# A change to a kernel

A Trainium2 kernel in raw Bass. Each change is traced through the code before it is run; then its result is given, and at the end why.

## The inputs

The reference program's inputs, by name, type and shape:

~~~text
L0_attn_x: float32 [2, 4096, 256]
L0_attn_W_el: float32 [256, 24]
L0_attn_b_el: float32 [24]
L0_attn_W_le: float32 [24, 256]
L0_attn_b_le: float32 [256]
L0_ffn_w1: float32 [256, 1024]
L0_ffn_b1: float32 [1024]
L0_ffn_w2: float32 [1024, 256]
L0_ffn_b2: float32 [256]
~~~

## The kernel

This version passes the check below. Parts that the changes do not touch are left out, as marked.

~~~python
import math
import struct
from contextlib import ExitStack
import concourse.bass as bass
from concourse import mybir
F32, F32R, BF16, U32 = mybir.dt.float32, mybir.dt.float32r, mybir.dt.bfloat16, mybir.dt.uint32
ALU = mybir.AluOpType
ACT = mybir.ActivationFunctionType
AX = mybir.AxisListType
P = 128
TOKENS, E, HID, LAT, SYN = 2 * 4096, 256, 1024, 24, 12
TILES = TOKENS // P
CT = 4
CTOK = CT * P
CHUNKS = TILES // CT
KB = E // P
MB = HID // P
HF = E // 2
HR = 4
BANK = 512
W1_PARTS = ((0, 2), (2, 4), (4, 6), (6, MB))
W1_LOADS = ((0, 2), (2, 4), (4, MB))
W2_PARTS = ((0, 2), (2, 4), (4, MB))
W2_LOADS = ((0, 4), (4, MB))
SCALES = (2, 4, 8, 16, 32)
NS = len(SCALES)
PREFIX = [s * s for s in SCALES]
FR = max(PREFIX) // E
FRE = FR * E // P
LN_EPS = 1e-5
SEG = 32
IDLE = 12
HALF = CT // 2
GTOK = HALF * P
HEAD = 1
GROUPS = 3
ROWS = GROUPS * SEG
LOOK = 4
LAST_PIECES = ((0, slice(0, CTOK)), (1, slice(0, GTOK)), (1, slice(GTOK, CTOK)))
SINE = [(-1.0) ** n / math.factorial(2 * n + 1) for n in range(8)]
PAIRS = len(SINE) // 2
COLS = 2 * KB
TOP_WORD = float(struct.unpack("<I", struct.pack("<f", 25.0))[0])
K_MASK = 0
K_CLOG = K_MASK + NS * FRE
K_NUM = K_CLOG + NS * FRE
K_INVN = K_NUM + FRE
K_C1 = K_INVN + NS
K_C2 = K_C1 + COLS
K_ODD = K_C2 + COLS
K_EVEN = K_ODD + PAIRS * COLS
K_WK = K_EVEN + PAIRS * COLS
K_END = K_WK + COLS
S_B1 = 0
S_BLE = S_B1 + MB
S_B2 = S_BLE + KB
S_WEL = S_B2 + KB
S_END = S_WEL + KB * LAT
def build(nc, x, xt, small, latent, w1, w2, ident, consts, basis, codes, out):
    ctx = ExitStack()
    with ctx:
        def sb(name, shape, dt):
            return ctx.enter_context(nc.sbuf_tensor(name, shape, dt))
        def ps(name, shape, dt):
            return ctx.enter_context(nc.psum_tensor(name, shape, dt))
        def sem(name):
            return ctx.enter_context(nc.semaphore(name))
        xt_sb = sb("xt_sb", [P, CHUNKS, KB, CTOK], F32)
        x_sb = [sb(f"x_sb{i}", [P, CT, E], F32) for i in range(2)]
        rows_sb = [sb(f"rows_sb{i}", [P, 2, CTOK], F32) for i in range(2)]
        xn0 = rows_sb[1][:, :, :].rearrange("p a (j e) -> p (a j) e", e=E)
        xc0 = rows_sb[0]
        xn = sb("xn", [P, KB, CTOK], F32)
        uv = sb("uv", [P, KB, CTOK], F32)
        xT_hi = [sb(f"xT_hi{i}", [P, KB, CTOK], F32R) for i in range(2)]
        xT_lo = [sb(f"xT_lo{i}", [P, KB, CTOK], F32R) for i in range(2)]
        uv_hi = sb("uv_hi", [P, KB, CTOK], F32R)
        uv_lo = sb("uv_lo", [P, KB, CTOK], F32R)
        h = [sb(f"h{i}", [P, CTOK], F32) for i in range(2)]
        h_hi = [sb(f"h_hi{i}", [P, CTOK], F32R) for i in range(HR)]
        h_lo = [sb(f"h_lo{i}", [P, CTOK], F32R) for i in range(HR)]
        late = xt_sb[:, CHUNKS - 4:CHUNKS, :, :].rearrange("p c k t -> p (c k t)")
        w1_f = late[:, 0:KB * HID].rearrange("p (k h) -> p k h", k=KB)
        w2_f = late[:, KB * HID:KB * HID + MB * E].rearrange("p (m e) -> p m e", m=MB)
        w1_hi = sb("w1_hi", [P, KB, HID], F32R)
        w1_lo = sb("w1_lo", [P, KB, HID], F32R)
        w2_hi = sb("w2_hi", [P, MB, E], F32R)
        w2_lo = sb("w2_lo", [P, MB, E], F32R)
        small_sb = sb("small_sb", [P, S_END], F32)
        latent_sb = sb("latent_sb", [LAT, 1 + E], F32)
        id_sb = sb("id_sb", [P, P], F32)
        con = sb("con", [P, K_END], F32)
        code_f = sb("code_f", [P, 2, P], F32)
        code = sb("code", [P, 2, P], BF16)
        bias = sb("bias", [P, KB], F32)
        wel_t = sb("wel_t", [P, 3, LAT], F32)
        basis_sb = sb("basis_sb", [P, KB, HF + E], F32)
        basis_w = sb("basis_w", [P, KB, E], F32)
        c_f = sb("c_f", [P, 2, HF], F32)
        c_hi = sb("c_hi", [P, 2, HF], F32R)
        c_lo = sb("c_lo", [P, 2, HF], F32R)
        cw = sb("cw", [P, KB, P], F32R)
        stats = sb("stats", [P, CT, 6], F32)
# ... lines 104 to 123 left out
        filt_w = sb("filt_w", [P, KB], F32)
        word = sb("word", [P, CTOK], BF16)
        rest = sb("rest", [LAT, CTOK], F32)
        cor = sb("cor", [ROWS, CTOK], BF16)
        le_t = sb("le_t", [LAT, 2, HF], F32)
        le_r1 = sb("le_r1", [LAT, 2, HF], F32)
        le_mid = sb("le_mid", [LAT, 2, HF], BF16)
        le3 = sb("le3", [ROWS, 2, HF], BF16)
        p_h = ps("p_h", [P, 2, BANK], F32)
        p_f = ps("p_f", [P, 2, BANK], F32)
        p_s = ps("p_s", [P, 2, BANK], F32)
        p_l = ps("p_l", [P, BANK], F32)
        p_g = ps("p_g", [P, BANK], F32)
# ... lines 137 to 168 left out
        rest_done, bits_done, checked = sem("rest_done"), sem("bits_done"), sem("checked")
        syn_done, cor_done, le_done = sem("syn_done"), sem("cor_done"), sem("le_done")
        ffn_added, sums_added, summed = sem("ffn_added"), sem("sums_added"), sem("summed")
        tail_down, tail_out = sem("tail_down"), sem("tail_out")
        link, pool_link = sem("link"), sem("pool_link")
        x_rows = x.rearrange("b s e -> (b s) e").rearrange("(p t) e -> p (t e)", p=P)
        rows_dram = nc.dram_tensor("rows_dram", (2, 2, P * CT), F32, kind="Internal").ap()
        CW = CT * E
        def nth(c, par):
            return 8 * (c + par)
        def all_to(c, par):
            return 8 * (c - par) + 16
        def half_tokens(part, g):
            return part[:, :, g * GTOK:(g + 1) * GTOK]
        def half_bank(g):
            return p_s[:, g, :].rearrange("p (k t) -> p k t", k=KB)
        def part_of(loads, m0):
            return [n for n, (a, b) in enumerate(loads) if a <= m0 < b][0]
        last_out = out[(CHUNKS - 1) * P:CHUNKS * P, :].rearrange("p (k t) -> p k t", k=KB)
        block = ctx.enter_context(nc.Block())
        @block.sync
        def _(sp):
            x0 = x_sb[0][:, :, :].rearrange("p j e -> p (j e)")
            for cols, arrived in ((slice(0, E), x_first[0]), (slice(E, HALF * E), x_first[1]),
                                  (slice(HALF * E, CW), x_in[0])):
                sp.dma_start(x0[:, cols], x_rows[:, cols]).then_inc(arrived, 16)
            def load_w1(n):
                cols = slice(W1_LOADS[n][0] * P, W1_LOADS[n][1] * P)
                sp.dma_start(w1_f[:, :, cols], w1[:, cols].rearrange("(k p) h -> p k h", p=P)).then_inc(w1_in[n], 16)
            def load_w2(n):
                m0, m1 = W2_LOADS[n]
                sp.dma_start(w2_f[:, m0:m1, :],
                             w2[m0 * P:m1 * P, :].rearrange("(m p) e -> p m e", p=P)).then_inc(w2_in[n], 16)
            def load_x(c):
                par = c % 2
                if c >= 2:
                    sp.wait_ge(stat_done, c)
                sp.dma_start(x_sb[par][:, :, :].rearrange("p j e -> p (j e)"),
                             x_rows[:, c * CW:(c + 1) * CW]).then_inc(x_in[par], 16)
            def load_xt(c):
                par = c % 2
                if c >= 2:
                    sp.wait_ge(xt_in[par], 8 * (c - par))
                if c == CHUNKS - 4:
                    sp.wait_ge(w1_ready, len(W1_PARTS))
                    sp.wait_ge(w2_ready, len(W2_PARTS))
                sp.dma_start(xt_sb[:, c, :, :].rearrange("p k t -> p (k t)"),
                             xt[c * P:(c + 1) * P, :]).then_inc(xt_in[par], 16)
            def spread_rows(c):
# ... lines 218 to 251 left out
            for c in range(1, CHUNKS - 1):
# ... lines 253 to 258 left out
                sp.dma_start(out[(c - 1) * P:c * P, :],
                             xt_sb[:, c - 1, :, :].rearrange("p k t -> p (k t)")).then_inc(stored, 16)
            sp.wait_ge(summed, KB * (CHUNKS - 1))
            sp.dma_start(out[(CHUNKS - 2) * P:(CHUNKS - 1) * P, :],
                         xt_sb[:, CHUNKS - 2, :, :].rearrange("p k t -> p (k t)")).then_inc(stored, 16)
            for n in (0, 2):
                k, tok = LAST_PIECES[n]
                sp.wait_ge(tail_out, n + 1)
                sp.dma_start(last_out[:, k, tok], xt_sb[:, CHUNKS - 1, k, tok]).then_inc(stored, 16)
            sp.wait_ge(stored, 16 * (CHUNKS - 1 + len(LAST_PIECES)))
        @block.gpsimd
        def _(pool):
# ... lines 271 to 277 left out
            def then(ins):
                links[0] += 1
                ins.then_inc(pool_link, 1)
                pool.wait_ge(pool_link, links[0])
            def inverse_root(step, par, tiles=slice(0, CT), mean=True):
                pool.wait_ge(stat_done, step + 1)
                nc.gpsimd.tensor_tensor(var_eps[:, tiles], mv[par][:, tiles, 1], eps[:, tiles],
                                        ALU.add).then_inc(veps_done, 1)
                if mean:
                    nc.gpsimd.tensor_copy(row_nums[par][:, 0, tiles], mv[par][:, tiles, 0]).then_inc(mean_done, 1)
                pool.wait_ge(veps_done, step + 1)
                nc.gpsimd.tensor_tensor(row_nums[par][:, 1, tiles], var_eps[:, tiles], minus_half[:, tiles],
                                        ALU.pow).then_inc(rstd_done, 1)
            def turn(c, first=False):
                if first:
                    pool.wait_ge(xc0_made, 1)
                else:
                    pool.wait_ge(scaled, c)
                    pool.wait_ge(u_lo, c)
                columns = xc0 if first else xn
                for k, op in enumerate((ALU.add, ALU.subtract)):
                    nc.gpsimd.tensor_tensor(uv[:, k, :], columns[:, 0, :], columns[:, 1, :], op).then_inc(turned, 1)
            for g in range(2):
                inverse_root(g, 0, slice(g * HALF, (g + 1) * HALF), mean=False)
            inverse_root(1 + HEAD, 1)
            pool.wait_ge(angle_made, 1)
# ... lines 304 to 310 left out
            nc.gpsimd.tensor_tensor(s4, s2, s2, ALU.mult)
            then(nc.gpsimd.tensor_tensor(quads[:], quads[:], even, ALU.add))
            by_two = quads[:].rearrange("p (n two) c -> p n two c", two=2)
            nc.gpsimd.tensor_tensor(weighted[:], t, con[:, K_WK:K_WK + COLS], ALU.mult)
            then(nc.gpsimd.tensor_tensor(halves2[:], by_two[:, :, 1, :], s2.unsqueeze(1).broadcast_to([P, 2, COLS]),
                                         ALU.mult))
            then(nc.gpsimd.tensor_tensor(halves2[:], halves2[:], by_two[:, :, 0, :], ALU.add))
            then(nc.gpsimd.tensor_tensor(series[:], halves2[:, 1, :], s4, ALU.mult))
            then(nc.gpsimd.tensor_tensor(series[:], series[:], halves2[:, 0, :], ALU.add))
            then(nc.gpsimd.tensor_tensor(series[:], series[:], weighted[:], ALU.mult))
            nc.gpsimd.tensor_tensor(filt_w[:], series[:, 0:KB], series[:, KB:2 * KB], ALU.mult).then_inc(filt_made, 1)
# ... lines 322 to 332 left out
        def _(act):
            act.wait_ge(pool_set, 2)
            nc.scalar.activation(early[:], eps[:], ACT.Gelu)
            def columns_hi(c, par):
                act.wait_ge(scaled, c)
                nc.scalar.copy(xT_hi[par][:, :, :], xn[:, :, :]).then_inc(t_hi, 1)
            def turned_hi(c, first=False):
                act.wait_ge(turned, KB * (c + 1))
                if not first:
                    act.wait_ge(wave_done, c)
                nc.scalar.copy(uv_hi[:, :, :], uv[:, :, :]).then_inc(u_hi, 1)
            def latents_rest(c, first=False):
                act.wait_ge(lat_done, c + 1)
                if not first:
                    act.wait_ge(bits_done, c)
                nc.scalar.mul(rest[:], p_l[SEG:SEG + LAT, :], -1.0).then_inc(rest_done, 1)
            def gelu(c, m, first=False):
                act.wait_ge(up_done, MB * c + m + 1)
                if not (first and m < 2):
                    act.wait_ge(h_lo_done, MB * c + m - 1)
                nc.scalar.activation(h[m % 2][:], p_h[:, m % 2, :], ACT.Gelu,
                                     bias=small_sb[:, S_B1 + m:S_B1 + m + 1]).then_inc(gelu_done, 1)
            def hidden_hi(c, m, first=False):
                act.wait_ge(gelu_done, MB * c + m + 1)
                if not (first and m < HR):
                    act.wait_ge(down_done, MB * c + m + 1 - HR)
                nc.scalar.copy(h_hi[m % HR][:], h[m % 2][:]).then_inc(h_hi_done, 1)
            def chunk(c, par):
                for m in range(MB):
                    gelu(c, m)
                    hidden_hi(c, m)
                    if m == 0:
                        latents_rest(c)
                    if m == 1:
                        turned_hi(c)
                    if m == 4:
                        columns_hi(c + 1, 1 - par)
            def first_branch_chunk(c, par):
                for m in range(MB):
                    gelu(c, m)
                    hidden_hi(c, m)
                    if m == 0:
                        latents_rest(c - 1, first=True)
                    if m == 2:
                        latents_rest(c)
                        turned_hi(c)
                    if m == 4:
                        columns_hi(c + 1, 1 - par)
            def last_chunk(c):
                for m in range(MB):
                    gelu(c, m)
                    hidden_hi(c, m)
                    if m == 0:
                        latents_rest(c)
                    if m == 1:
                        turned_hi(c)
                k, tok = LAST_PIECES[1]
                act.wait_ge(tail_out, 2)
                act.dma_start(last_out[:, k, tok], xt_sb[:, CHUNKS - 1, k, tok]).then_inc(stored, 16)
            def w1_part_hi(n):
                cols = slice(W1_PARTS[n][0] * P, W1_PARTS[n][1] * P)
                act.wait_ge(w1_in[part_of(W1_LOADS, W1_PARTS[n][0])], 16)
                nc.scalar.copy(w1_hi[:, :, cols], w1_f[:, :, cols]).then_inc(w1_hi_ready, 1)
            def w2_part_hi(n):
                m0, m1 = W2_PARTS[n]
                act.wait_ge(w2_in[part_of(W2_LOADS, m0)], 16)
                nc.scalar.copy(w2_hi[:, m0:m1, :], w2_f[:, m0:m1, :]).then_inc(w2_hi_ready, 1)
            w1_part_hi(0)
            for g in range(2):
# ... lines 402 to 419 left out
            for g in range(2):
                last = nc.scalar.copy(half_tokens(xc0, g), half_bank(g))
            last.then_inc(xc0_made, 1)
            gelu(0, 4, first=True)
            hidden_hi(0, 4, first=True)
# ... lines 425 to 435 left out
            for k in range(KB):
                nc.scalar.mul(basis_w[:, k, :], basis_sb[:, k, HF:HF + E], filt_w[:, k:k + 1]).then_inc(basis_wd, 1)
            gelu(0, 7, first=True)
            hidden_hi(0, 7, first=True)
# ... lines 440 to 460 left out
        def _(dve):
# ... lines 462 to 466 left out
            def then(ins):
                links[0] += 1
                ins.then_inc(link, 1)
                dve.wait_ge(link, links[0])
            def statistics(c, par):
                dve.wait_ge(x_in[par], all_to(c, par))
                for j in range(CT):
                    last = nc.vector.bn_stats(stats[:, j, :], x_sb[par][:, j, :])
                last.then_inc(stats_made, 1)
            def aggregate(par, tiles=range(CT)):
                for j in tiles:
                    last = nc.vector.bn_aggr(mv[par][:, j, :], stats[:, j, :])
                last.then_inc(stat_done, 1)
            def columns(c):
                return xt_sb[:, bass.ds(c, 1), :, :].rearrange("p c k t -> p (c k) t")
            def to_halves(numbers):
                return numbers.unsqueeze(1).broadcast_to([P, KB, CTOK])
            def centre(c, par):
                dve.wait_ge(xt_in[par], all_to(c, par))
                dve.wait_ge(rows_in[par], nth(c, par))
                if not (isinstance(c, int) and c == 1):
                    dve.wait_ge(turned, KB * c)
                    dve.wait_ge(t_hi, c - 1)
                nc.vector.tensor_tensor(xn[:, :, :], columns(c), to_halves(rows_sb[par][:, 0, :]),
                                        ALU.subtract).then_inc(centred, 1)
            def scale(c, par):
                dve.wait_ge(centred, c)
                nc.vector.tensor_tensor(xn[:, :, :], xn[:, :, :], to_halves(rows_sb[par][:, 1, :]),
                                        ALU.mult).then_inc(scaled, 1)
            def columns_lo(c, par):
                dve.wait_ge(t_hi, c)
                nc.vector.tensor_tensor(xT_lo[par][:, :, :], xn[:, :, :], xT_hi[par][:, :, :].bitcast(F32),
                                        ALU.subtract).then_inc(t_lo, 1)
            def turned_lo(c):
                dve.wait_ge(u_hi, c + 1)
                nc.vector.tensor_tensor(uv_lo[:, :, :], uv[:, :, :], uv_hi[:, :, :].bitcast(F32),
                                        ALU.subtract).then_inc(u_lo, 1)
            def hidden_lo(c, m):
                dve.wait_ge(h_hi_done, MB * c + m + 1)
                nc.vector.tensor_tensor(h_lo[m % HR][:], h[m % 2][:], h_hi[m % HR][:].bitcast(F32),
                                        ALU.subtract).then_inc(h_lo_done, 1)
            def take_bits(c, par):
                dve.wait_ge(rest_done, c + 1)
                nc.vector.scalar_tensor_tensor(out=word[SEG * par:SEG * par + LAT, :], in0=p_l[0:LAT, :],
                                               scalar=latent_sb[:, 0:1], in1=rest[:],
                                               op0=ALU.add, op1=ALU.is_gt).then_inc(bits_done, 1)
            def correct(c, gone=1):
                dve.wait_ge(checked, c + 1 + gone)
                nc.vector.tensor_scalar(cor[:], p_g[0:ROWS, :].bitcast(U32), TOP_WORD, None,
                                        ALU.is_gt).then_inc(cor_done, 1)
            def take_checks(c):
                dve.wait_ge(checked, c + 1)
                nc.vector.tensor_scalar(word[3 * SEG:3 * SEG + SYN, :], p_g[3 * SEG:3 * SEG + SYN, :], 0.5, None,
                                        ALU.is_gt).then_inc(syn_done, 1)
            def add_ffn(c):
                dve.wait_ge(down_done, MB * (c + 1))
                for k in range(KB):
                    xc = columns(c)[:, k, :]
                    nc.vector.scalar_tensor_tensor(out=xc, in0=p_f[:, k, :], scalar=bias[:, k:k + 1], in1=xc,
                                                   op0=ALU.add, op1=ALU.add).then_inc(ffn_added, 1)
            def add_sums(c):
                dve.wait_ge(le_done, c + 1)
                if not (isinstance(c, int) and c == CHUNKS - 1):
                    dve.wait_ge(ffn_added, KB * (c + 1))
                for k in range(KB):
                    xc = columns(c)[:, k, :]
                    nc.vector.tensor_tensor(xc, p_s[:, 0, :], xc, ALU.add).then_inc(sums_added, 1)
            def add_differences(c):
                dve.wait_ge(sums_added, KB * (c + 1))
                for k, op in ((0, ALU.add), (1, ALU.subtract)):
                    xc = columns(c)[:, k, :]
                    nc.vector.tensor_tensor(xc, xc, p_s[:, 1, :], op).then_inc(summed, 1)
            def chunk(c, par):
                b = c - 1
                statistics(c + 1, 1 - par)
                add_ffn(b)
                dve.wait_ge(stats_made, c + HEAD + 2)
                hidden_lo(c, 0)
                aggregate(1 - par)
                take_bits(c, par)
                hidden_lo(c, 1)
                turned_lo(c)
                hidden_lo(c, 2)
                correct(b)
                take_checks(c)
                hidden_lo(c, 3)
                centre(c + 1, 1 - par)
                scale(c + 1, 1 - par)
                hidden_lo(c, 4)
                add_sums(b)
                columns_lo(c + 1, 1 - par)
                hidden_lo(c, 5)
                add_differences(b)
                hidden_lo(c, 6)
                hidden_lo(c, 7)
            def first_branch_chunk(c, par):
                b = c - 1
                statistics(c + 1, 1 - par)
                add_ffn(b)
                dve.wait_ge(stats_made, c + HEAD + 2)
                hidden_lo(c, 0)
                aggregate(1 - par)
                take_bits(b, 1 - par)
                hidden_lo(c, 1)
                hidden_lo(c, 2)
                turned_lo(c)
                take_checks(b)
                take_bits(c, par)
                hidden_lo(c, 3)
                centre(c + 1, 1 - par)
                scale(c + 1, 1 - par)
                hidden_lo(c, 4)
                correct(b)
                take_checks(c)
                columns_lo(c + 1, 1 - par)
                hidden_lo(c, 5)
                add_sums(b)
                hidden_lo(c, 6)
                add_differences(b)
                hidden_lo(c, 7)
            def last_chunk(c, par):
                b = c - 1
                add_ffn(b)
                hidden_lo(c, 0)
                take_bits(c, par)
                hidden_lo(c, 1)
                turned_lo(c)
                hidden_lo(c, 2)
                correct(b)
                take_checks(c)
                hidden_lo(c, 3)
                hidden_lo(c, 4)
                add_sums(b)
                add_differences(b)
                hidden_lo(c, 5)
                correct(c)
                hidden_lo(c, 6)
                hidden_lo(c, 7)
                add_sums(c)
                add_differences(c)
                dve.wait_ge(summed, KB * (c + 1))
                for k, tok in LAST_PIECES:
                    dve.wait_ge(tail_down, k + 1)
                    xc = xt_sb[:, c, k, tok]
                    nc.vector.scalar_tensor_tensor(out=xc, in0=p_f[:, k, tok], scalar=bias[:, k:k + 1], in1=xc,
                                                   op0=ALU.add, op1=ALU.add).then_inc(tail_out, 1)
            def w1_part_lo(n):
                cols = slice(W1_PARTS[n][0] * P, W1_PARTS[n][1] * P)
                dve.wait_ge(w1_hi_ready, n + 1)
                nc.vector.tensor_tensor(w1_lo[:, :, cols], w1_f[:, :, cols], w1_hi[:, :, cols].bitcast(F32),
                                        ALU.subtract).then_inc(w1_ready, 1)
            def w2_part_lo(n):
                m0, m1 = W2_PARTS[n]
                dve.wait_ge(w2_hi_ready, n + 1)
                nc.vector.tensor_tensor(w2_lo[:, m0:m1, :], w2_f[:, m0:m1, :], w2_hi[:, m0:m1, :].bitcast(F32),
                                        ALU.subtract).then_inc(w2_ready, 1)
            def normalise(g):
                dve.wait_ge(rstd_done, g + 1)
                for j in range(g * HALF, (g + 1) * HALF):
                    last = nc.vector.tensor_scalar(xn0[:, j, :], x_sb[0][:, j, :], mv[0][:, j, 0:1],
                                                   row_nums[0][:, 1, j:j + 1], ALU.subtract, ALU.mult)
                last.then_inc(xn0_done, 1)
            for j in range(HALF):
                dve.wait_ge(x_first[j], 16)
                last = nc.vector.bn_stats(stats[:, j, :], x_sb[0][:, j, :])
            last.then_inc(stats_made, 1)
            dve.wait_ge(stats_made, 1)
            aggregate(0, range(HALF))
            dve.wait_ge(x_in[0], 16)
            for j in range(HALF, CT):
                last = nc.vector.bn_stats(stats[:, j, :], x_sb[0][:, j, :])
            last.then_inc(stats_made, 1)
            dve.wait_ge(stats_made, 2)
            aggregate(0, range(HALF, CT))
            for g in range(2):
                normalise(g)
            w1_part_lo(0)
            for g in range(2):
                dve.wait_ge(t0_hi, g + 1)
                nc.vector.tensor_tensor(half_tokens(xT_lo[0], g), half_bank(g), half_tokens(xT_hi[0], g).bitcast(F32),
                                        ALU.subtract).then_inc(t0_lo, 1)
            table = [P, NS, FRE]
            masks = con[:, K_MASK:K_MASK + NS * FRE].rearrange("p (s f) -> p s f", f=FRE)
            logs = con[:, K_CLOG:K_CLOG + NS * FRE].rearrange("p (s f) -> p s f", f=FRE)
            numbers = con[:, K_NUM:K_NUM + FRE].unsqueeze(1).broadcast_to(table)
            values = fr_v[:, :].unsqueeze(1).broadcast_to(table)
            w1_part_lo(1)
            first_rows = p_s[:, :, :].rearrange("p g (a t) -> p (g a) t", t=P)[:, :, 0]
            nc.vector.tensor_copy(fr_v[:, :], first_rows).then_inc(fr_taken, 1)
            dve.wait_ge(fr_taken, 1)
            dve.wait_ge(con_in, 16)
            then(nc.vector.tensor_tensor(fr_a[:], values, masks, ALU.mult))
            nc.vector.tensor_reduce(fr_s[:, 0, :], fr_a[:], AX.X, ALU.add).then_inc(part_sums, 1)
            hidden_lo(0, 0)
            w2_part_lo(0)
            dve.wait_ge(fr_summed, 1)
            then(nc.vector.tensor_tensor(fr_s[:, 1, :], p_g[:, 0:NS], con[:, K_INVN:K_INVN + NS], ALU.mult))
            then(nc.vector.tensor_tensor(fr_b[:], values, fr_s[:, 1, :].unsqueeze(2).broadcast_to(table), ALU.is_gt))
            then(nc.vector.tensor_tensor(fr_a[:], fr_b[:], masks, ALU.mult))
            nc.vector.tensor_reduce(fr_s[:, 2, :], fr_a[:], AX.X, ALU.add).then_inc(part_counts, 1)
            statistics(1, 1)
            hidden_lo(0, 1)
            w1_part_lo(2)
            dve.wait_ge(stats_made, 3)
            aggregate(1)
            hidden_lo(0, 2)
            dve.wait_ge(fr_counted, 1)
            then(nc.vector.tensor_scalar(fr_s[:, 3, :], p_g[:, 8:8 + NS], 1.0, None, ALU.max))
            then(nc.vector.tensor_tensor(fr_b[:], numbers, fr_s[:, 3, :].unsqueeze(2).broadcast_to(table), ALU.is_equal))
            then(nc.vector.tensor_tensor(fr_a[:], fr_b[:], logs, ALU.mult))
            nc.vector.tensor_reduce(fr_d[:, 0:1], fr_a[:].rearrange("p s f -> p (s f)"), AX.X,
                                    ALU.add).then_inc(logged, 1)
            w1_part_lo(3)
            w2_part_lo(1)
# ... lines 681 to 684 left out
            then(nc.vector.scalar_tensor_tensor(out=scaled_d[:], in0=dim.broadcast_to([P, COLS]), scalar=0.2,
                                                in1=con[:, K_C2:K_C2 + COLS], op0=ALU.mult, op1=ALU.add))
            nc.vector.scalar_tensor_tensor(out=angle[:], in0=scaled_d[:], scalar=dim, in1=con[:, K_C1:K_C1 + COLS],
                                           op0=ALU.mult, op1=ALU.subtract).then_inc(angle_made, 1)
# ... lines 689 to 691 left out
            wel = small_sb[:, S_WEL:S_END].rearrange("p (k l) -> p k l", k=KB)
            nc.vector.tensor_tensor(wel_t[:, 0, :], wel[:, 0, :], wel[:, 1, :], ALU.add)
            nc.vector.tensor_tensor(wel_t[:, 1, :], wel[:, 0, :], wel[:, 1, :], ALU.subtract)
            nc.vector.tensor_tensor(wel_t[:, 2, :], wel[:, 1, :], wel[:, 0, :], ALU.subtract).then_inc(wel_turned, 1)
            then(nc.vector.tensor_tensor(bias[:], small_sb[:, S_BLE:S_BLE + KB], small_sb[:, S_B2:S_B2 + KB], ALU.add))
            dve.wait_ge(latent_in, 16)
            nc.vector.tensor_tensor(le_t[:, 0, :], latent_sb[:, 1:1 + HF], latent_sb[:, 1 + HF:1 + E], ALU.add)
            nc.vector.tensor_tensor(le_t[:, 1, :], latent_sb[:, 1:1 + HF], latent_sb[:, 1 + HF:1 + E],
                                    ALU.subtract).then_inc(le_turned, 1)
            hidden_lo(0, 5)
# ... lines 702 to 710 left out
            dve.wait_ge(cw_hi_ready, 1)
            latent_made = p_g[:, SEG:SEG + KB * LAT].rearrange("p (k l) -> p k l", k=KB)
            nc.vector.tensor_tensor(cw[:, :, SEG:SEG + LAT], latent_made, cw[:, :, 0:LAT].bitcast(F32),
                                    ALU.subtract).then_inc(c_ready, 1)
            columns_lo(1, 1)
            turned_lo(0)
            dve.wait_ge(le_second, 1)
            nc.vector.tensor_tensor(le3[2 * SEG:2 * SEG + LAT, :, :], le_r1[:], le_mid[:],
                                    ALU.subtract).then_inc(le_ready, 1)
            dve.wait_ge(xt_in[0], 16)
            first_branch_chunk(1, 1)
            with dve.Fori(1, CHUNKS // 2 - 1) as i:
                for u in range(2):
                    chunk(2 * i + u, u)
            chunk(CHUNKS - 2, 0)
            last_chunk(CHUNKS - 1, 1)
        @block.tensor
        def _(pe):
            mm = nc.tensor.matmul
            def up(c, par, m, first=False):
                if m == 0 and not first:
                    pe.wait_ge(t_lo, c)
                for n, (m0, _) in enumerate(W1_PARTS):
                    if first and m == m0:
                        pe.wait_ge(*((w1_hi_ready, 1) if n == 0 else (w1_ready, n + 1)))
                if not (first and m < 2):
                    pe.wait_ge(gelu_done, MB * c + m - 1)
                groups = 2 if first and m == 0 else 1
                for g in range(groups):
                    tok = slice(g * CTOK // groups, (g + 1) * CTOK // groups)
                    n = 0
                    for w, xp in ((w1_hi, xT_hi), (w1_lo, xT_hi), (w1_hi, xT_lo)):
                        if groups == 2:
                            if w is w1_lo and g == 0:
                                pe.wait_ge(w1_ready, 1)
                            elif w is w1_hi:
                                pe.wait_ge(t0_hi if xp is xT_hi else t0_lo, g + 1)
                        for k in range(KB):
                            last = mm(p_h[:, m % 2, tok], w[:, k, m * P:(m + 1) * P], xp[par][:, k, tok],
                                      start=(n == 0), stop=(n == 3 * KB - 1))
                            n += 1
                last.then_inc(up_done, 1)
            def down(c, m, first=False):
                pe.wait_ge(h_hi_done, MB * c + m + 1)
                if m == 0 and not first:
                    pe.wait_ge(ffn_added, KB * c)
                for n, (m0, _) in enumerate(W2_PARTS):
                    if first and m == m0:
                        pe.wait_ge(w2_ready, n + 1)
                r = m % HR
                for a in range(2):
                    for w in (w2_hi, w2_lo):
                        mm(p_f[:, a, :], w[:, m, a * HF:(a + 1) * HF], h_hi[r][:], start=(m == 0 and w is w2_hi), stop=False,
                           skip_group_check=True)
                pe.wait_ge(h_lo_done, MB * c + m + 1)
                for a in range(2):
                    last = mm(p_f[:, a, :], w2_hi[:, m, a * HF:(a + 1) * HF], h_lo[r][:], start=False, stop=(m == MB - 1),
                              skip_group_check=True)
                last.then_inc(down_done, 1)
            def last_down(c, m):
                pe.wait_ge(h_lo_done, MB * c + m + 1)
                r = m % HR
                for a in range(2):
                    for n, (w, hp) in enumerate(((w2_hi, h_hi), (w2_lo, h_hi), (w2_hi, h_lo))):
                        last = mm(p_f[:, a, :], w[:, m, a * HF:(a + 1) * HF], hp[r][:], start=False, stop=(n == 2),
                                  skip_group_check=True)
                    last.then_inc(tail_down, 1)
            def latents(c, par, first=False):
                if not first:
                    pe.wait_ge(bits_done, c)
                n = 0
                for xp in (xT_hi, xT_lo):
                    for k in range(KB):
                        last = mm(p_l[:, :], cw[:, k, :], xp[par][:, k, :], start=(n == 0), stop=(n == 2 * KB - 1))
                        n += 1
                last.then_inc(lat_done, 1)
            def filtered(c, first=False):
                pe.wait_ge(u_lo, c + 1)
                if not first:
                    pe.wait_ge(summed, KB * c)
                for k in range(2):
                    for n, (w, xp) in enumerate(((c_hi, uv_hi), (c_lo, uv_hi), (c_hi, uv_lo))):
                        last = mm(p_s[:, k, :], w[:, k, :], xp[:, k, :], start=(n == 0), stop=False,
                                  skip_group_check=True)
                last.then_inc(wave_done, 1)
            def checks(c, par):
                if isinstance(c, int) and c == 0:
                    pe.wait_ge(bits_done, 1)
                elif isinstance(c, int) and c == CHUNKS:
                    pe.wait_ge(syn_done, c)
                else:
                    pe.wait_ge(bits_done, c + 1)
                    pe.wait_ge(syn_done, c)
                mm(p_g[:, :], code[:, par, :], word[:], start=True, stop=True).then_inc(checked, 1)
            def le_products(c):
                pe.wait_ge(cor_done, c + 1)
                for a in range(2):
                    last = mm(p_s[:, a, :], le3[:, a, :], cor[:], start=False, stop=True, skip_group_check=True)
                last.then_inc(le_done, 1)
            def chunk(c, par):
                b = c - 1
                for m in range(MB):
                    up(c, par, m)
                    if m == 0:
                        latents(c, par)
                    if m == 1:
                        filtered(b)
                    if m >= 2:
                        down(c, m - 2)
                    if m == 2:
                        checks(c, par)
                    if m == 4:
                        le_products(b)
                down(c, MB - 2)
                down(c, MB - 1)
            def first_branch_chunk(c, par):
                b = c - 1
                for m in range(MB):
                    up(c, par, m)
                    if m == 0:
                        pe.wait_ge(c_ready, 1)
                        latents(b, 1 - par, first=True)
                    if m == 2:
                        latents(c, par)
                        filtered(b, first=True)
                    if m >= 2:
                        down(c, m - 2)
                    if m == 2:
                        pe.wait_ge(code_ready, 1)
                        pe.wait_ge(word_set, 3)
                        checks(b, 1 - par)
                    if m == 4:
                        checks(c, par)
                    if m == 5:
                        pe.wait_ge(le_ready, 2)
                        le_products(b)
                down(c, MB - 2)
                down(c, MB - 1)
            def last_chunk(c, par):
                b = c - 1
                for m in range(MB):
                    up(c, par, m)
                    if m == 0:
                        latents(c, par)
                    if m == 1:
                        filtered(b)
                    if m >= 2:
                        down(c, m - 2)
                    if m == 2:
                        checks(c, par)
                    if m == 4:
                        le_products(b)
                        checks(c + 1, 1 - par)
                    if m == 7:
                        filtered(c)
                        le_products(c)
                down(c, MB - 2)
                last_down(c, MB - 1)
            def circulant():
                pe.wait_ge(basis_wd, KB)
                for k in range(KB):
                    last = mm(p_l[:, 0:E], basis_sb[:, k, 0:HF], basis_w[:, k, :], start=(k == 0), stop=(k == KB - 1))
                last.then_inc(c_made, 1)
            def latent_weights():
                pe.wait_ge(c_copied, 1)
                pe.wait_ge(wel_turned, 1)
                for k in range(KB):
                    at = SEG + k * LAT
                    mm(p_g[:, at:at + LAT], c_f[:, 0, :], wel_t[:, 0, :], start=True, stop=False, skip_group_check=True)
                    last = mm(p_g[:, at:at + LAT], c_f[:, 1, :], wel_t[:, 1 + k, :], start=False, stop=True,
                              skip_group_check=True)
                last.then_inc(cw_made, 1)
            def summed_over(at, n, parts, ready, done):
                pe.wait_ge(ready, 1)
                mm(p_g[:, at:at + n], ones[:], parts, start=True, stop=True, skip_group_check=True).then_inc(done, 1)
            pe.wait_ge(idle_set, 1)
            for _ in range(IDLE):
                mm(p_f[:, 0, :], idle[:, 0:P], idle[:], start=True, stop=True)
            pe.wait_ge(id_in, 16)
            for g in range(2):
                pe.wait_ge(xn0_done, g + 1)
                for k in range(KB):
                    for j in range(HALF):
                        last = nc.tensor.transpose(half_bank(g)[:, k, j * P:(j + 1) * P],
                                                   xn0[:, g * HALF + j, k * P:(k + 1) * P], id_sb[:])
                last.then_inc(t0_done, 1)
            pe.wait_ge(pool_set, 3)
            for m in range(LOOK):
                up(0, 0, m, first=True)
                if m == 2:
                    summed_over(0, NS, fr_s[:, 0, :], part_sums, fr_summed)
            for m in range(MB):
                down(0, m, first=True)
                if m == 0:
                    summed_over(8, NS, fr_s[:, 2, :], part_counts, fr_counted)
                if m == 1:
                    summed_over(16, 1, fr_d[:, 0:1], logged, dim_made)
                if m == 4:
                    circulant()
                if m == 6:
                    latent_weights()
                if m + LOOK < MB:
                    up(0, 0, m + LOOK, first=True)
            first_branch_chunk(1, 1)
            with pe.Fori(1, CHUNKS // 2 - 1) as i:
                for u in range(2):
                    chunk(2 * i + u, u)
            chunk(CHUNKS - 2, 0)
            last_chunk(CHUNKS - 1, 1)
def constants():
    import numpy as np
    f4 = np.float32
    con = np.zeros((P, K_END), f4)
    lx = np.log(np.array(SCALES, np.float64))
    n = len(SCALES)
    den = n * np.sum(lx * lx) - np.sum(lx) ** 2
# ... lines 927 to 939 left out
    weight = np.where((r == 0) | (r == E // 2), 1.0, 2.0) / E / 2
    turned = np.concatenate([basis[:, :HF], basis[:, :HF] + basis[:, HF:], basis[:, :HF] - basis[:, HF:]], axis=1)
    by_block = lambda v: v.reshape(KB, P).T
    ka = ka.astype(np.float64)
# ... lines 944 to 961 left out
        here, before = SEG * par, SEG * (1 - par)
# ... lines 963 to 969 left out
def layouts(inputs):
    import numpy as np
    x = np.asarray(inputs["L0_attn_x"])
    rows = x.reshape(P, CHUNKS, CT, KB, P).transpose(1, 4, 3, 0, 2)
    first = rows[0].swapaxes(2, 3).reshape(1, P, KB * CTOK)
    xt = np.concatenate([first, rows[1:].reshape(CHUNKS - 1, P, KB * CTOK)]).reshape(CHUNKS * P, KB * CTOK)
    on_rows = lambda v, n: np.asarray(v).reshape(n, P, -1).transpose(1, 0, 2).reshape(P, -1)
    small = np.concatenate([on_rows(inputs["L0_ffn_b1"], MB), on_rows(inputs["L0_attn_b_le"], KB),
                            on_rows(inputs["L0_ffn_b2"], KB), on_rows(inputs["L0_attn_W_el"], KB)], axis=1)
    latent = np.concatenate([np.asarray(inputs["L0_attn_b_el"])[:, None], np.asarray(inputs["L0_attn_W_le"])], axis=1)
    return {"x": x, "xt": xt, "small": small, "latent": latent,
            "w1": np.asarray(inputs["L0_ffn_w1"]), "w2": np.asarray(inputs["L0_ffn_w2"])}
def kernel(**inputs):
    import numpy as np
    import concourse.bacc as bacc
    from concourse.bass_utils import run_bass_kernel_spmd as run
    nc = bacc.Bacc("TRN2", target_bir_lowering=False, num_devices=1)
    args = []
    arrays = {name: np.ascontiguousarray(a) for name, a in layouts(inputs).items()}
    for name, a in zip(("ident", "consts", "basis", "codes"), constants()):
        arrays[name] = a
    for name, a in arrays.items():
        args.append(nc.dram_tensor(name, a.shape, mybir.dt.from_np(a.dtype), kind="ExternalInput").ap())
    out = nc.dram_tensor("out", (CHUNKS * P, KB * CTOK), F32, kind="ExternalOutput").ap()
    build(nc, *args, out)
    r = run(nc, [arrays], core_ids=[0])
    done = np.asarray(r.results[0]["out"]).reshape(CHUNKS, P, KB, CTOK)
    first = done[0].reshape(P, KB, CT, P).swapaxes(2, 3)[None]
    rows = np.concatenate([first, done[1:].reshape(CHUNKS - 1, P, KB, P, CT)])
    return np.ascontiguousarray(rows.transpose(3, 0, 4, 2, 1)).reshape(2, 4096, E)
~~~

## The check

Each version is built for the chip and then run in the instruction-level simulator with its race detector on. The run must end, and the outputs must be finite and agree with the reference within bounds. A version can fail by a data race, a semaphore race, a deadlock, NaN or inf, wrong values, a read of memory that it has not written, or a refusal by the build. The simulator fills memory that was never written with NaN and refuses most reads of bytes that still belong to an earlier tile. The race detector takes semaphore waits and drains, with what follows from them, as order. Queue order serves between TensorE's matmuls and transposes, except in the row-tile case below; on another engine it does not order a compute instruction's write after an earlier compute instruction's read, whatever the distance. It also counts as data races, when nothing orders them, two engines on one PSUM bank and 32-partition quadrant, reads included; two matmuls from different row tiles of one tiling mode into one bank and quadrant; and two Pool instructions in which different Q7 cores both read or both write the same 16 partitions, the cores being counted from each operand's start partition. A wait on an engine's compute instruction covers its earlier compute instructions. Most reads of SBUF or PSUM bytes last written under another tensor's name are refused, padding included.

## Change 1, to the kernel above

~~~diff
--- before.py
+++ after.py
@@ -36,7 +36,7 @@
 GROUPS = 3
 ROWS = GROUPS * SEG
 LOOK = 4
-LAST_PIECES = ((0, slice(0, CTOK)), (1, slice(0, GTOK)), (1, slice(GTOK, CTOK)))
+LAST_PIECES = ((slice(0, KB), slice(0, GTOK)), (slice(0, 1), slice(GTOK, CTOK)), (slice(1, KB), slice(GTOK, CTOK)))
 SINE = [(-1.0) ** n / math.factorial(2 * n + 1) for n in range(8)]
 PAIRS = len(SINE) // 2
 COLS = 2 * KB
@@ -526,8 +526,7 @@
                                                    op0=ALU.add, op1=ALU.add).then_inc(ffn_added, 1)
             def add_sums(c):
                 dve.wait_ge(le_done, c + 1)
-                if not (isinstance(c, int) and c == CHUNKS - 1):
-                    dve.wait_ge(ffn_added, KB * (c + 1))
+                dve.wait_ge(ffn_added, KB * (c + 1))
                 for k in range(KB):
                     xc = columns(c)[:, k, :]
                     nc.vector.tensor_tensor(xc, p_s[:, 0, :], xc, ALU.add).then_inc(sums_added, 1)
@@ -601,15 +600,18 @@
                 hidden_lo(c, 5)
                 correct(c)
                 hidden_lo(c, 6)
+                dve.wait_ge(le_done, c + 1)
+                for k in range(KB):
+                    xc = xt_sb[:, c, k, :]
+                    nc.vector.scalar_tensor_tensor(out=xc, in0=p_s[:, 0, :], scalar=bias[:, k:k + 1], in1=xc,
+                                                   op0=ALU.add, op1=ALU.add).then_inc(sums_added, 1)
                 hidden_lo(c, 7)
-                add_sums(c)
                 add_differences(c)
                 dve.wait_ge(summed, KB * (c + 1))
-                for k, tok in LAST_PIECES:
-                    dve.wait_ge(tail_down, k + 1)
+                for n, (k, tok) in enumerate(LAST_PIECES):
+                    dve.wait_ge(tail_down, 1 + min(n, 1))
                     xc = xt_sb[:, c, k, tok]
-                    nc.vector.scalar_tensor_tensor(out=xc, in0=p_f[:, k, tok], scalar=bias[:, k:k + 1], in1=xc,
-                                                   op0=ALU.add, op1=ALU.add).then_inc(tail_out, 1)
+                    nc.vector.tensor_tensor(xc, p_f[:, k, tok], xc, ALU.add).then_inc(tail_out, 1)
             def w1_part_lo(n):
                 cols = slice(W1_PARTS[n][0] * P, W1_PARTS[n][1] * P)
                 dve.wait_ge(w1_hi_ready, n + 1)
@@ -770,10 +772,12 @@
             def last_down(c, m):
                 pe.wait_ge(h_lo_done, MB * c + m + 1)
                 r = m % HR
-                for a in range(2):
-                    for n, (w, hp) in enumerate(((w2_hi, h_hi), (w2_lo, h_hi), (w2_hi, h_lo))):
-                        last = mm(p_f[:, a, :], w[:, m, a * HF:(a + 1) * HF], hp[r][:], start=False, stop=(n == 2),
-                                  skip_group_check=True)
+                for g in range(2):
+                    tok = slice(g * GTOK, (g + 1) * GTOK)
+                    for a in range(2):
+                        for n, (w, hp) in enumerate(((w2_hi, h_hi), (w2_lo, h_hi), (w2_hi, h_lo))):
+                            last = mm(p_f[:, a, tok], w[:, m, a * HF:(a + 1) * HF], hp[r][:, tok], start=False,
+                                      stop=(n == 2), skip_group_check=True)
                     last.then_inc(tail_down, 1)
             def latents(c, par, first=False):
                 if not first:
@@ -861,7 +865,7 @@
                     if m == 4:
                         le_products(b)
                         checks(c + 1, 1 - par)
-                    if m == 7:
+                    if m == 6:
                         filtered(c)
                         le_products(c)
                 down(c, MB - 2)
~~~

### Trace

1. The hunks in order.
- `LAST_PIECES` now holds pairs of slices: (both k, tokens 0 to 255), (k 0, tokens 256 to 511), (k 1, tokens 256 to 511). SP, ACT and DVE use it.
- `add_sums` loses its exemption for c = CHUNKS-1 and always waits on `ffn_added`.
- DVE `last_chunk`: `add_sums(c)` is replaced by an inline loop before `hidden_lo(c, 7)`. It reads `p_s[:, 0, :]` and `bias`, writes `xt_sb`, and increments `sums_added`.
- DVE tail: `tail_down` thresholds become `1 + min(n, 1)`, and each piece is a plain add of `p_f` into `xt_sb`.
- PE `last_down`: the outer loop is now the token half g, the inner loop is a, with one `tail_down` increment per g.
- PE `last_chunk`: `filtered(c)` and `le_products(c)` move from m == 7 to m == 6.
Constants: TILES = 64, CHUNKS = 16, CTOK = 512, GTOK = 256, KB = 2, MB = 8, and c = 15 in the last chunk.

2. Do the new slices give matching shapes in the stores? SP n = 0 takes `last_out[:, 0:2, 0:256]` and `xt_sb[:, 15, 0:2, 0:256]`, both [128, 2, 256]. SP n = 2 takes both sides as [128, 1, 256], and ACT's piece 1 is likewise [128, 1, 256]. The three pieces cover both k and all 512 tokens once. SP waits on `tail_out` 1 and then 3, ACT on 2, and DVE increments once per piece. `stored` still ends at 16 * (15 + 3). Shapes and counts close.

3. Does removing the exemption in `add_sums` block anything? The printed calls are `add_sums(b)`, and b is at most 14. At b = 14 the wait is `ffn_added` >= 30, met by `add_ffn(14)` earlier in `last_chunk`. The call with c = 15, which would have needed 32, has been removed. It closes.

4. Can the moved PE work at m == 6 deadlock with DVE? PE at m = 6 runs `up(15, 6)`, `down(15, 4)`, then `filtered(15)`, which waits on `u_lo` >= 16 and `summed` >= 30. DVE does `turned_lo(15)` after `hidden_lo(c, 1)`, giving 16, and `add_differences(14)` before `hidden_lo(c, 5)`, giving 30. Then `le_products(15)` waits on `cor_done` >= 16 from `correct(15)`. That stands after `hidden_lo(c, 5)` and itself waits on `checked` >= 17.
`checks(16)` was issued at m = 4, and its `syn_done` >= 16 comes from `take_checks(15)` before `hidden_lo(c, 3)`. `hidden_lo(15, 5)` needs `up(15, 5)`, which PE ran at m = 5. So PE reaches `le_done` = 16.
DVE meanwhile runs `hidden_lo(15, 6)`, whose `up(15, 6)` came before `filtered(15)` on PE, and then waits on `le_done` >= 16. PE needs nothing from `hidden_lo(15, 7)` until `last_down`; `down(15, 5)` and `down(15, 6)` need `h_lo_done` 126 and 127, that is, `hidden_lo` 5 and 6. No cycle appears.

5. Are the inline sums ordered and legal? `p_s` is written by `filtered(15)` and `le_products(15)`, and `le_done` is incremented by the last matmul. A wait on that covers PE's earlier writes, and later PE work leaves `p_s` alone. The instruction has one PSUM tensor input, `p_s`; `xc` is in SBUF and `bias` is a [P, 1] scalar.
`bias` was made with a `then` wait. `xt_sb` chunk 15 was last read by `centre(15, 1)`, whose completion DVE waited for through `centred` in `scale(15, 1)`. `sums_added` reaches 32, exactly what `add_differences(15)` waits for. `summed` reaches 32 before the tail. The bias is added once here and no longer in the tail, so the arithmetic agrees.

6. Does `tail_down` count as DVE expects? `last.then_inc(tail_down, 1)` keeps its indentation of 20 spaces, which is now the body of `for g`, after the `a` loop. So 1 arrives after the g = 0 matmuls on both a, and 2 after those of g = 1. DVE waits for 1, 2, 2. Each piece reads columns that are finished at that count, so the values themselves are complete.

7. Is anything else using the same PSUM banks when DVE reads piece 0? `p_f = ps("p_f", [P, 2, BANK], F32)` has BANK = 512, so `p_f[:, a, :]` is 2048 bytes, one whole bank per a. Tokens 0 to 255 are bytes 0 to 1023 of that bank, and tokens 256 to 511 are bytes 1024 to 2047 of the same one. The split by g therefore lies within a bank, for each of two banks.
By hand on PE: g = 0 issues three matmuls to bank a = 0 and three to bank a = 1, the last giving `tail_down` = 1. Then g = 1 issues three into `p_f[:, 0, 256:512]` and three into `p_f[:, 1, 256:512]`, with no wait before them.
By hand on DVE: n = 0 has `dve.wait_ge(tail_down, 1)` and then reads `p_f[:, 0:2, 0:256]`, both banks on all four quadrants.

8. Does any order tie that read to the g = 1 matmuls? The g = 1 matmuls follow the g = 0 ones on the PE queue and wait on no DVE semaphore; `h_lo_done` is waited for once at the top of `last_down`. The DVE read waits only for count 1, which covers g = 0 and earlier. Count 2 is waited for only at n = 1, after the n = 0 read is issued. So a PE write and a DVE read of one bank and quadrant stand unordered, twice over.
The columns are disjoint, but the Trainium skill's PSUM page states that disjoint columns of one bank and quadrant still collide and that the hardware does not arbitrate. The check counts the same as a data race.

9. Did the old split have this shape? Its first piece was k = 0 over all 512 tokens, after all three a = 0 matmuls; the remaining matmuls went to a = 1, the other bank. The old count 1 therefore left no PE write to the bank being read. The new token split loses that separation.

10. The remaining places: pieces 1 and 2 wait for count 2, after which PE has no more writes to `p_f`, so those reads are clean. The three tail writes to `xt_sb` are disjoint, and each is stored only after its `tail_out` count. Partly left out are, among others, constants, kernel and spread_rows; none of the parts left out adds an order between `last_down` and the tail.

11. Weighing: waits, counts, shapes and arithmetic hold, and no deadlock was found. The one fault is piece 0 of the tail, reading both banks of `p_f` while the g = 1 matmuls write them with nothing between, on every schedule. The forecast is that the race detector reports a PSUM bank conflict between PE and DVE on `p_f`.

Verdict before the run: it fails with a data race (chance of passing: 3 in 100).

### Result

The version failed with a data race.

~~~text
PsumBankConflict: PSUM bank conflict (core 0): DVE READ(p_f) and the earlier PE WRITE(p_f) both use PSUM bank 2, partitions 0-31, and nothing orders them: the earlier instruction is PE instruction #1783 and engine DVE is only synchronized with PE instructions through #1780.
Prior Instruction I-2264 :  PE Matmult out=[dt.float32@p_f_set+256:[[1024, 128], [1, 256]]] in=[dt.float32r@h_lo3_set+256:[[512, 128], [1, 256]], dt.float32r@w2_hi_set+1792:[[2048, 128], [1, 128]]] start_tensor_calc=False stop_tensor_calc=True tile_size=(128, 128) tile_position=(0, 0) 
Current Instruction I-1292 : DVE TensorTensor wait:S[tail_down]>=1 out=[dt.float32@xt_sb_set+15360:[[16384, 128], [512, 2], [1, 256]]] in=[dt.float32@p_f_set:[[1024, 128], [512, 2], [1, 256]], dt.float32@xt_sb_set+15360:[[16384, 128], [512, 2], [1, 256]]] op=AluOpType.add  update:S[tail_out]++1
~~~

## Trying a fix

Steps 7 and 8 found it. PE instruction #1780 gives `tail_down` 1; #1783, I-2264, is the third g = 1 matmul on a = 0, at `p_f` +256. DVE I-1292 waits for only 1 and reads `p_f` from offset 0 in PSUM bank 2. It needs count 2.

~~~diff
--- before.py
+++ after.py
@@ -609,6 +609,6 @@
                 add_differences(c)
                 dve.wait_ge(summed, KB * (c + 1))
-                for n, (k, tok) in enumerate(LAST_PIECES):
-                    dve.wait_ge(tail_down, 1 + min(n, 1))
+                for k, tok in LAST_PIECES:
+                    dve.wait_ge(tail_down, 2)
                     xc = xt_sb[:, c, k, tok]
                     nc.vector.tensor_tensor(xc, p_f[:, k, tok], xc, ALU.add).then_inc(tail_out, 1)
~~~

Count 2 comes from PE's last matmul on `p_f`, so all three reads follow every write to both banks. `last_down` waits for nothing from the tail, so no cycle arises, and it still gives exactly two increments. The token-half pieces, the early bias add and the move to m == 6 stay. The remaining risk is a second fault in the moved `p_s` work or the stores; its waits, recounted, close. Chance of passing: 93 in 100.

The patched version passed the check.

The run confirms that waiting for count 2 removes the conflict on `p_f`; the patched version was not run on a chip. The patch cures the fault: each tail read now follows PE's last write to both banks. It gives up the overlap of piece 0 with the g = 1 matmuls, while the token-half pieces stay. With a as the outer loop of `last_down` and pieces by k, an early read could be kept.

## Why change 1 failed

The deciding rule is the check's and the Trainium skill's PSUM page's: two engines on one bank and 32-partition quadrant need an order, whatever the columns. Before the change, the loop over a and the wait for `k + 1` kept PE's remaining writes in the other bank. By the skill page a chip raises `PSUM_COLLISION` on overlap and reads may be wrong.

The trace in hindsight. The forecast before the first run was right. Steps 7 and 8 decided it, and step 9 holds too. Step 10 is wrong to count `kernel` among the parts that are partly left out: it is printed in full, and the forecast does not rest on this. The patched version keeps the move to m == 6 and the inline sums, so its pass settles the deadlock and ordering doubts of steps 4 and 5 for the simulator; no run tested either hunk alone. The deciding steps 7 and 8 rest on printed lines alone; the `h_lo_done` counts of step 4 also take in `hidden_lo` calls of chunk 0 that are left out.

To carry over. When a PSUM producer's work is re-split so that a consumer on another engine can start earlier, check that the pieces still fall in different banks (or quadrants): disjoint columns of one bank do not separate a TensorE write from a VectorE read. Where they share a bank and quadrant, either the consumer waits for the last write there, or the producer's later writes there wait for the consumer's read.
